# A change to a kernel

A Trainium2 kernel in raw Bass. Each change is traced through the code before it is run; then its result is given, and at the end why.

## The inputs

The reference program's inputs, by name, type and shape:

~~~text
x: float32 [4, 256, 256]
itok_BxS_13_99985: int32 [4, 256]
ctx_2048: float32 [4, 256, 256]
L0_attn_kv_k: float32 [32, 128, 256]
L0_attn_kv_v: float32 [32, 128, 256]
L0_attn_Wq: float32 [256, 256]
L0_attn_Wo: float32 [256, 256]
L0_ffn_gate_w: float32 [64, 256]
L0_ffn_w_gate_up: float32 [64, 352, 256]
L0_ffn_w_down: float32 [64, 256, 176]
L0_ffn_ws_gate_up: float32 [704, 256]
L0_ffn_ws_down: float32 [256, 352]
~~~

## The kernel

This version passes the check below. Parts that the changes do not touch are left out, as marked.

~~~python
import numpy as np
import concourse.bass as bass
from concourse import mybir
from contextlib import ExitStack
F32 = mybir.dt.float32
BF16 = mybir.dt.bfloat16
I32 = mybir.dt.int32
U32 = mybir.dt.uint32
ALU = mybir.AluOpType
ACT = mybir.ActivationFunctionType
AX = mybir.AxisListType
P = 128
T, D = 1024, 256
DC = D // P
QT = T // P
HEADS, HD = 16, 16
KV = 4096
# ... lines 18 to 24 stand in the diff
AHEAD = 3
HALF = 512
# ... lines 27 to 39 stand in the diff
    flat = oT[:, :, :].rearrange("p h t -> p (h t)")
    taken = [0]
    def early(*shape):
        size = int(np.prod(shape))
        view = flat[:, taken[0]:taken[0] + size]
        taken[0] += size
        if len(shape) > 1:
            view = view.rearrange("p (a n) -> p a n", a=shape[0])
        return view
    def early_bf16(*shape):
        size = int(np.prod(shape))
        view = flat[:, taken[0]:taken[0] + size // 2].bitcast(BF16)
        taken[0] += size // 2
        names = {2: ("p (a n) -> p a n", {"a": shape[0]}),
                 3: ("p (a b n) -> p a b n", {"a": shape[0], "b": shape[1] if len(shape) > 2 else 1})}
        return view.rearrange(names[len(shape)][0], **names[len(shape)][1])
    xT = early(DC, T)
# ... lines 57 to 71 stand in the diff
    mres2 = sb("mres2", [P, QT], F32)
    m3 = sb("m3", [P, QT, 3], BF16)
    ident = sb("ident_bf", [P, P], BF16)
    zero = sb("zero", [P, ZT * D], F32)
    Mb = pb("Mb", [P, 2, 1024])
    Sb = pb("Sb", [P, 2, HALF])
    Ob = pb("Ob", [P, 2, HALF])
    Qb = Mb[:, :, :].rearrange("p a (b n) -> p (a b) n", b=2)
# ... lines 80 to 86 stand in the diff
    s_kc = sem("s_kc")
    s_ks = sem("s_ks")
    s_kp = sem("s_kp")
    s_kpo = sem("s_kpo")
    s_qw = sem("s_qw")
    s_kw = [[sem(f"s_kw{c}{i}") for i in range(2)] for c in range(DC)]
    s_zero = sem("s_zero")
    s_zf = sem("s_zf")
    s_const = sem("s_const")
    s_stack = [sem(f"s_stack{b}") for b in range(RING)]
    s_vload = [sem(f"s_vload{b}") for b in range(2)]
    s_v = sem("s_v")
# ... lines 99 to 102 left out
    s_mt = sem("s_mt")
    s_qm = sem("s_qm")
    s_st = sem("s_st")
# ... lines 106 to 167 stand in the diff
                load_v(h + 1, (b + 1) % 2)
            if stack:
# ... lines 170 to 177 stand in the diff
                         ).then_inc(s_zf, 16)
        for h in range(1, RING):
            head(h, h, True, True)
        with sp.Fori(1, HEADS // RING - 1) as i:
            for b in range(RING):
                head(RING * i + b, b, True, True)
# ... lines 184 to 189 stand in the diff
        def link(ins):
# ... lines 191 to 217 stand in the diff
            link(nc.gpsimd.tensor_copy(part[:, 1, :], res[:, :]))
            nc.gpsimd.tensor_tensor(part[:, 2, :], res[:, :], part[:, 1, :], ALU.subtract).then_inc(s_kp, 1)
            pool.wait_ge(s_kp, i + 1)
        pad_v(1, 1, 1, False)
        for h in range(2, RING):
# ... lines 223 to 227 left out
    def _(act):
        for n in range(4):
            act.wait_ge(s_q, n + 1)
            nc.scalar.activation(qpart[:, n, 0, :], Qb[:, n, :], ACT.Copy).then_inc(s_qc, 1)
# ... lines 232 to 242 stand in the diff
            act.wait_ge(s_mt, h + 1)
            nc.scalar.activation(qstack[b][ROWS:ROWS + MROWS, :], Sb[ROWS:ROWS + MROWS, :, :]
                                 .rearrange("p a n -> p (a n)"), ACT.Copy).then_inc(s_qm, 1)
        def head(h, b, last):
            for n in range(STEPS):
                kt, half = n // 2, n % 2
# ... lines 249 to 262 stand in the diff
                head(RING * i + b, b, False)
        for h in range(HEADS - RING, HEADS):
            head(h, h % RING, h == HEADS - 1)
# ... lines 266 to 273 stand in the diff
            nc.vector.tensor_tensor(res, Qb[:, n, :], qpart[:, n, 0, :], ALU.subtract).then_inc(s_qs, 1)
            dve.wait_ge(s_qc, 2 * n + 2)
# ... lines 276 to 288 stand in the diff
        CHAIN = 5
        def maxima(h, first):
            for j in range(PAIRS):
                dve.wait_ge(s_mx, PAIRS * h + j + 1)
                nc.vector.tensor_reduce(mx4[:, j // 4, j % 4:j % 4 + 1], Mb[:, j % 2, :], AX.X,
                                        ALU.max).then_inc(s_mred, 1)
            dve.wait_ge(s_mred, PAIRS * (h + 1))
# ... lines 296 to 303 left out
            nc.vector.tensor_tensor(m3[:, :, 2], mres2[:, :], m3[:, :, 1], ALU.subtract).then_inc(s_m3, 1)
# ... lines 305 to 311 left out
    def _(pe):
        pe.wait_ge(s_x, 32)
        for n in range(4):
            c, half = n // 2, n % 2
# ... lines 316 to 319 left out
        def pair(h, b, j, prologue):
            if not (prologue and j < 2):
                pe.wait_ge(s_mred, PAIRS * h + j - 1)
            qt, kc = j // 4, j % 4
            for u in range(2):
                k0 = kc * 1024 + u * HALF
                last = nc.tensor.matmul(Mb[:, j % 2, u * HALF:(u + 1) * HALF], qstack[b][0:ROWS, qt * P:(qt + 1) * P],
                                        kstack[b][0:ROWS, k0:k0 + HALF], start=True, stop=True)
            last.then_inc(s_mx, 1)
        def max_rows(h):
            pe.wait_ge(s_m3, h + 1)
            for qt in range(QT):
# ... lines 332 to 398 stand in the diff
    std = sb("std", [P, QT], F32)
# ... lines 400 to 470 stand in the diff
        root(1)
        for qt in range(QT):
            act.wait_ge(s_tr, qt + 1)
            nc.scalar.activation(x1T[:, :, qt * P:(qt + 1) * P], banks[2 + qt % 2][:, 0, 0:D]
                                 .rearrange("p (c n) -> p c n", c=DC), ACT.Copy).then_inc(s_x1T, 1)
        for n in range(4 * E1):
            act.wait_ge(s_z, n + 1)
            if n >= 2:
                act.wait_ge(s_h, n - 1)
            nc.scalar.activation(silu[:, n % 2, :], banks[n % 4][:, 0, :], ACT.Silu).then_inc(s_si, 1)
        root(2)
    @block.vector
    def _(dve):
        order = [0]
        def link(ins):
# ... lines 486 to 502 stand in the diff
            nc.vector.tensor_scalar(var[:, :], mv[:, :, 1], EPS, None, ALU.add).then_inc(s_var, 1)
            dve.wait_ge(s_std, nth)
            link(nc.vector.reciprocal(rstd[:, :], std[:, :]))
# ... lines 506 to 554 stand in the diff
            for g in range(4):
                last = nc.tensor.matmul(banks[qt % 2][:, 0, 0:D], att[:, g, qt * P:(qt + 1) * P], woT[:, g, :],
# ... lines 557 to 573 stand in the diff
            if qt >= 2:
                pe.wait_ge(s_sum, QT + qt - 1)
            for e in range(E1):
# ... lines 577 to 580 left out
NE, FFN, TOPK = 64, 176, 6
FC = FFN // 2
SF = 2 * FFN
SFC = SF // FC
UNROLL = 4
# ... lines 586 to 604 stand in the diff
    scores = sb("scores", [P, QT, NE], F32)
    top = sb("top", [P, QT, 8], F32)
    topi = sb("topi", [P, QT, 8], U32)
# ... lines 608 to 616 left out
    base = sb("base", [P, NE], F32)
# ... lines 618 to 643 left out
    rstd = sb("rstd3", [P, QT], F32)
    A = [pb(f"A{b}", [P, HALF]) for b in range(2)]
    G = [pb(f"G{b}", [P, HALF]) for b in range(2)]
# ... lines 647 to 655 stand in the diff
    s_lg = sem("m_lg")
    s_sub = sem("m_sub")
# ... lines 658 to 670 left out
    s_st = sem("m_st")
# ... lines 672 to 687 left out
    s_var, s_std, s_y, s_out = sem("m_var"), sem("m_std"), sem("m_y"), sem("m_out")
# ... lines 689 to 700 left out
    def after(engine, s, value, n, first):
        if not (isinstance(n, int) and n < first):
# ... lines 703 to 711 stand in the diff
            sp.dma_start(wgu[r][:, :], a["wgu"][bass.ds(e, 1), :, :].rearrange("o p n -> p (o n)")).then_inc(s_w[r], 16)
            sp.dma_start(wd[r][:, :], a["wd"][bass.ds(e, 1), :, :].rearrange("o p n -> p (o n)")).then_inc(s_w[r], 16)
        def load_rows(n, r):
            sp.dma_start(xg[r][:, :], xs[bass.ds(n * P, P), :]).then_inc(s_xg[r], 16)
# ... lines 716 to 720 left out
        def step(n, r, last):
# ... lines 722 to 726 left out
            sp.dma_start(ys[bass.ds(n * P, P), :], yt[r][:, :]).then_inc(s_sto[r], 16)
        steps(sp, step)
        sp.wait_ge(s_y, QT)
        sp.dma_start(out, acc[:, :, :]).then_inc(s_out, 16)
# ... lines 731 to 754 stand in the diff
                                         None).then_inc(s_sc, 16)
        for r in range(UNROLL):
            pool.wait_ge(s_sto[r], 16 * ROUNDS)
        for n in range(PICKS):
            if n >= GRING:
                pool.wait_ge(s_acc, QT + n - GRING + 1)
            nc.gpsimd.indirect_dma_start(back[n % GRING][:, :], None, ys,
                                         bass.IndirectOffsetOnAxis(ap=slots[:, n:n + 1], axis=0)).then_inc(s_bk[n % GRING], 16)
    @block.scalar
    def _(act):
        for qt in range(QT):
            act.wait_ge(s_tr, qt + 1)
            nc.scalar.activation(x2T[:, :, qt * P:(qt + 1) * P], A[qt % 2][:, 0:D]
                                 .rearrange("p (c n) -> p c n", c=DC), ACT.Copy).then_inc(s_x2T, 1)
        act.wait_ge(s_sub, 1)
        nc.scalar.activation(scores[:, :, :], logits[:, :, :], ACT.Exp).then_inc(s_ex, 1)
        for qt in range(QT):
# ... lines 772 to 774 left out
            nc.scalar.activation(ssilu[:, :], G[0][:, 0:SF], ACT.Silu).then_inc(s_ss, 1)
            act.wait_ge(s_st, qt + 1)
            if qt >= 1:
                act.wait_ge(s_sy, qt)
            nc.scalar.activation(shidT[:, :], H[0][0:FC, :], ACT.Copy).then_inc(s_shT, 1)
        def move(n, b):
            act.wait_ge(s_tx, n + 1)
            after(act, s_gu, n - 1, n, 2)
            nc.scalar.activation(xgT[b][:, :], A[b][:, 0:D], ACT.Copy).then_inc(s_xT, 1)
# ... lines 784 to 796 left out
        act.wait_ge(s_var, 1)
        nc.scalar.activation(std[:, :], var[:, :], ACT.Sqrt).then_inc(s_std, 1)
    @block.vector
    def _(dve):
        order = [0]
        def link(ins):
            order[0] += 1
# ... lines 804 to 810 stand in the diff
        nc.vector.tensor_tensor(logits[:, :, :], lg, spread(red[:, 0, :]), ALU.subtract).then_inc(s_sub, 1)
        dve.wait_ge(s_ex, 1)
        link(nc.vector.tensor_reduce(red[:, 1, :], scores[:, :, :], AX.X, ALU.add))
        link(nc.vector.reciprocal(red[:, 2, :], red[:, 1, :]))
        link(nc.vector.tensor_tensor(scores[:, :, :], scores[:, :, :], spread(red[:, 2, :]), ALU.mult))
        for qt in range(QT):
# ... lines 817 to 848 left out
        nc.vector.tensor_scalar(past[:, :], iota[0:NE, 0:TILES], cend[:, 0:1], None, ALU.is_ge).then_inc(s_past, 1)
        dve.wait_ge(s_ow, 1)
        nc.vector.tensor_scalar(owner[:, :], H[0][0:1, P:P + TILES], float(NE - 1), None, ALU.min).then_inc(s_row, 1)
        for qt in range(QT):
            dve.wait_ge(s_ss, qt + 1)
            dve.wait_ge(s_sg, 2 * qt + 2)
            if qt >= 1:
                dve.wait_ge(s_st, qt)
            nc.vector.tensor_tensor(shid[:, :], G[1][:, 0:SF], ssilu[:, :], ALU.mult).then_inc(s_sh, 1)
            dve.wait_ge(s_sy, qt + 1)
            nc.vector.tensor_tensor(acc[:, qt, :], Y[0][:, 0:D], x2[:, qt, :], ALU.add).then_inc(s_acc, 1)
        def multiply(n, b):
            dve.wait_ge(s_si, n + 1)
            after(dve, s_th, n - 1, n, 2)
            nc.vector.tensor_tensor(hid[b][:, :], G[b][:, FFN:2 * FFN], silu[b][:, :], ALU.mult).then_inc(s_h, 1)
        multiply(0, 0)
        def step(n, r, last):
# ... lines 866 to 868 left out
            nc.vector.tensor_copy(hidT[b][:, :], H[b][0:FC, 0:2 * P]).then_inc(s_hT, 1)
# ... lines 870 to 873 left out
            nc.vector.tensor_copy(yt[r][:, :], Y[b][:, 0:D]).then_inc(s_yc, 1)
        steps(dve, step)
        for n in range(PICKS):
# ... lines 877 to 879 left out
            nc.vector.scalar_tensor_tensor(out=acc[:, qt, :], in0=back[n % GRING][:, :], scalar=wt[:, j, qt:qt + 1],
                                           in1=acc[:, qt, :], op0=ALU.mult, op1=ALU.add).then_inc(s_acc, 1)
        dve.wait_ge(s_acc, QT + PICKS)
        for qt in range(QT):
            link(nc.vector.bn_stats(stats[:, qt, :], acc[:, qt, :]))
            link(nc.vector.bn_aggr(mv[:, qt, :], stats[:, qt, :]))
        nc.vector.tensor_scalar(var[:, :], mv[:, :, 1], EPS, None, ALU.add).then_inc(s_var, 1)
        dve.wait_ge(s_std, 1)
        link(nc.vector.reciprocal(rstd[:, :], std[:, :]))
        for qt in range(QT):
            nc.vector.tensor_scalar(acc[:, qt, :], acc[:, qt, :], mv[:, qt, 0:1], rstd[:, qt:qt + 1], ALU.subtract,
# ... lines 891 to 897 stand in the diff
            for c in range(DC):
# ... lines 899 to 905 stand in the diff
                                        gateT[:, c, :], start=(c == 0), stop=(c == DC - 1))
        last.then_inc(s_lg, 1)
        pe.wait_ge(s_any, 1)
        for qt in range(QT):
# ... lines 910 to 918 left out
        nc.tensor.matmul(H[0][0:NE, 1:2], upto[:, :], ctilef[:, :], start=True, stop=True).then_inc(s_ce, 1)
        pe.wait_ge(s_past, 1)
        nc.tensor.matmul(H[0][0:1, P:P + TILES], onesf[0:NE, 0:1], past[:, :], start=True, stop=True).then_inc(s_ow, 1)
        pe.wait_ge(s_row, 1)
        for qt in range(QT):
# ... lines 924 to 935 left out
            last.then_inc(s_st, 1)
# ... lines 937 to 976 left out
            if not (last_round and r >= UNROLL - 2):
                turn_rows(n + 2, (r + 2) % UNROLL, b)
# ... lines 979 to 992 stand in the diff
    from concourse.bass_utils import run_bass_kernel_spmd as run
    chunks = lambda m: np.ascontiguousarray(m.reshape(-1, P, m.shape[1]).transpose(1, 0, 2))
    xs = np.asarray(x).reshape(T, D)
    wo = np.asarray(L0_attn_Wo).T.reshape(4, 4, HD, D)
# ... lines 997 to 1010 left out
    rows = lambda m, p: np.ascontiguousarray(m.transpose(0, 2, 1).reshape(m.shape[0], -1, p, m.shape[1])
# ... lines 1012 to 1024 left out
~~~

## The check

Each version is built for the chip and then run in the instruction-level simulator with its race detector on. The run must end, and the outputs must be finite and agree with the reference within bounds. A version can fail by a data race, a semaphore race, a deadlock, NaN or inf, wrong values, a read of memory that it has not written, or a refusal by the build. The simulator fills memory that was never written with NaN and refuses most reads of bytes that still belong to an earlier tile. The race detector takes semaphore waits and drains, with what follows from them, as order. Queue order serves between TensorE's matmuls and transposes, except in the row-tile case below; on another engine it does not order a compute instruction's write after an earlier compute instruction's read, whatever the distance. It also counts as data races, when nothing orders them, two engines on one PSUM bank and 32-partition quadrant, reads included; two matmuls from different row tiles of one tiling mode into one bank and quadrant; and two Pool instructions in which different Q7 cores both read or both write the same 16 partitions, the cores being counted from each operand's start partition. A wait on an engine's compute instruction covers its earlier compute instructions. Most reads of SBUF or PSUM bytes last written under another tensor's name are refused, padding included.

## Change 1, to the kernel above

~~~diff
--- before.py
+++ after.py
@@ -18,7 +18,8 @@
 KT = KV // P
 SCALE = 1.0 / 4.0
 EPS = 1e-5
-GROUPS = [(0, 0), (0, 1), (1, 0), (1, 1), (2, 0), (0, 2)]
+GROUPS = [(0, 0), (0, 1), (0, 2), (1, 0), (1, 1), (2, 0)]
+RUNS = [(0, 3), (1, 2), (2, 1)]
 ROWS = len(GROUPS) * HD
 MROWS = 3
 RING = 4
@@ -27,13 +28,14 @@
 PAIRS = QT * KV // 1024
 FIRST_PAIRS = 4
 STEPS = 2 * KT
+QUARTER = 256
 SG = KT // 4
-CH = 1024
+CHS = [1024, 512]
 ZT = 2
 E1 = 4
 F1 = 256
 VOCAB = 12500
-def attention(nc, ctx, a, oT, xs):
+def attention(nc, ctx, a, oT, keep, xs):
     sb = lambda name, shape, dt: ctx.enter_context(nc.sbuf_tensor(name, shape, dt))
     pb = lambda name, shape: ctx.enter_context(nc.psum_tensor(name, shape, F32))
     sem = lambda name: ctx.enter_context(nc.semaphore(name))
@@ -57,15 +59,15 @@
     wqT = early(DC, D)
     kstack = [sb(f"kstack{b}", [ROWS + MROWS, KV], BF16) for b in range(RING)]
     qstack = [sb(f"qstack{b}", [ROWS + MROWS, T], BF16) for b in range(RING)]
-    ksrc = [[early(CH) for i in range(2)], [sb(f"ksrc{i}", [P, CH], F32) for i in range(2)]]
-    kres = [[early(CH) for i in range(2)], [sb(f"kres{i}", [P, CH], F32) for i in range(2)]]
-    kpart = [[early_bf16(3, CH) for i in range(2)], [sb(f"kpart{i}", [P, 3, CH], BF16) for i in range(2)]]
+    ksrc = [[early(CHS[0]) for i in range(4)], [sb(f"ksrc{i}", [P, CHS[1]], F32) for i in range(2)]]
+    kres = [[early(CHS[0]) for i in range(2)], [sb(f"kres{i}", [P, CHS[1]], F32) for i in range(2)]]
+    kpart = [[early_bf16(3, CHS[0]) for i in range(2)], [sb(f"kpart{i}", [P, 3, CHS[1]], BF16) for i in range(2)]]
     qpart = early_bf16(4, 3, HALF)
     qres = kres[0][0]
     vstage = [sb(f"vstage{b}", [P, KT, HD], F32) for b in range(2)]
     vpad = [sb(f"vpad{b}", [P, KT, 32], F32) for b in range(2)]
-    ones = sb("ones", [P, KT, HD], F32)
     weights = sb("weights", [P, 2, 4, T], F32)
+    keep = dict(keep, ids=weights[:, 0, 0, :].bitcast(I32), idf=weights[:, 0, 1, :], ge=weights[:, 1, 0:3, :])
     mx4 = sb("mx4", [P, QT, 4], F32)
     mneg = sb("mneg", [P, QT], F32)
     mres = sb("mres", [P, QT], F32)
@@ -80,7 +82,7 @@
     kparts = nc.dram_tensor("kparts", [3, D, KV], BF16, kind="Internal").ap()
     qparts = nc.dram_tensor("qparts", [3, D, T], BF16, kind="Internal").ap()
     s_x = sem("s_x")
-    s_ksrc = [sem(f"s_ksrc{c}{i}") for c in range(DC) for i in range(2)]
+    s_ksrc = [[sem(f"s_ksrc{c}{i}") for i in range(len(ksrc[c]))] for c in range(DC)]
     s_q = sem("s_q")
     s_qc = sem("s_qc")
     s_qs = sem("s_qs")
@@ -106,62 +108,66 @@
     s_exp = sem("s_exp")
     s_pv = sem("s_pv")
     s_ot = sem("s_ot")
+    s_ids = sem("s_ids")
+    FREE = 8
     block = ctx.enter_context(nc.Block())
-    NCH = KV // CH
-    LOADED = 2 * len(GROUPS) * 16
+    LOADED = 2 * len(RUNS) * 16
+    NCHS = [KV // ch for ch in CHS]
     @block.sync
     def _(sp):
         def load_chunk(c, i):
-            if i >= 2:
-                if c == 0:
-                    sp.wait_ge(s_ks, 2 * (i - 1))
-                else:
-                    sp.wait_ge(s_kp, i - 1)
-            sp.dma_start(ksrc[c][i % 2][:, :], a["kT"][:, c, i * CH:(i + 1) * CH]).then_inc(s_ksrc[2 * c + i % 2], 16)
+            buffers = len(ksrc[c])
+            if i >= buffers:
+                sp.wait_ge(s_kp, i - buffers + 1)
+            sp.dma_start(ksrc[c][i % buffers][:, :], a["kT"][:, c, i * CHS[c]:(i + 1) * CHS[c]]
+                         ).then_inc(s_ksrc[c][i % buffers], 16)
         def store_chunk(c, i):
             if c == 0:
                 sp.wait_ge(s_ks, 2 * (i + 1))
             else:
                 sp.wait_ge(s_kp, i + 1)
-            for part in range(3):
-                sp.dma_start(kparts[part, c * P:(c + 1) * P, i * CH:(i + 1) * CH],
-                             kpart[c][i % 2][:, part, :]).then_inc(s_kw[c][i % 2], 16)
+            sp.dma_start(kparts[:, c * P:(c + 1) * P, i * CHS[c]:(i + 1) * CHS[c]].rearrange("a p n -> p a n"),
+                         kpart[c][i % 2][:, :, :]).then_inc(s_kw[c][i % 2], 16)
         def load_stack(h, b):
-            for g, (kp, qp) in enumerate(GROUPS):
-                rows = slice(g * HD, (g + 1) * HD)
-                sp.dma_start(kstack[b][rows, :], kparts[kp, bass.ds(h * HD, HD), :]).then_inc(s_stack[b], 16)
-                sp.dma_start(qstack[b][rows, :], qparts[qp, bass.ds(h * HD, HD), :]).then_inc(s_stack[b], 16)
+            row = 0
+            for part, n in RUNS:
+                rows = slice(row, row + n * HD)
+                sp.dma_start(kstack[b][rows, :].rearrange("(g d) n -> g d n", g=n),
+                             kparts[part:part + 1, bass.ds(h * HD, HD), :].broadcast_to([n, HD, KV])
+                             ).then_inc(s_stack[b], 16)
+                sp.dma_start(qstack[b][rows, :].rearrange("(g d) n -> g d n", g=n),
+                             qparts[0:n, bass.ds(h * HD, HD), :]).then_inc(s_stack[b], 16)
+                row += n * HD
         def load_v(h, b):
             sp.dma_start(vstage[b][:, :, :], a["v"][bass.ds(h, 1), :, :].rearrange("o p n -> p (o n)")
                          .rearrange("p (k d) -> p k d", k=KT)).then_inc(s_vload[b], 16)
         sp.dma_start(wqT[:, :, :], a["wqT"]).then_inc(s_x, 16)
         sp.dma_start(xT[:, :, :], a["xT"]).then_inc(s_x, 16)
-        for i in range(2):
+        for i in range(NCHS[0]):
             load_chunk(0, i)
-        for i in range(NCH):
-            if i + 2 < NCH:
-                load_chunk(0, i + 2)
-            store_chunk(0, i)
+        sp.dma_start(keep["ids"][:, :], a["ids"].rearrange("(o t) -> o t", o=1).broadcast_to([P, T])).then_inc(s_ids, 16)
         load_v(0, 0)
         for n in range(4):
             sp.wait_ge(s_qs, 2 * (n + 1))
             c, half = n // 2, n % 2
-            for part in range(3):
-                sp.dma_start(qparts[part, c * P:(c + 1) * P, half * HALF:(half + 1) * HALF],
-                             qpart[:, n, part, :]).then_inc(s_qw, 16)
-        sp.wait_ge(s_qw, 12 * 16)
+            sp.dma_start(qparts[:, c * P:(c + 1) * P, half * HALF:(half + 1) * HALF].rearrange("a p n -> p a n"),
+                         qpart[:, n, :, :]).then_inc(s_qw, 16)
+        for i in range(NCHS[0]):
+            store_chunk(0, i)
+        sp.wait_ge(s_qw, 4 * 16)
         for i in range(2):
-            sp.wait_ge(s_kw[0][i], 3 * 16 * (NCH // 2))
+            sp.wait_ge(s_kw[0][i], 16 * (NCHS[0] // 2))
         for h in range(AHEAD):
             load_stack(h, h)
         for i in range(2):
             load_chunk(1, i)
-        for i in range(NCH):
-            if i + 2 < NCH:
+        load_v(1, 1)
+        for i in range(NCHS[1]):
+            if i + 2 < NCHS[1]:
                 load_chunk(1, i + 2)
             store_chunk(1, i)
         for i in range(2):
-            sp.wait_ge(s_kw[1][i], 3 * 16 * (NCH // 2))
+            sp.wait_ge(s_kw[1][i], 16 * (NCHS[1] // 2))
         def head(h, b, stack, v):
             if v:
                 sp.wait_ge(s_v, h)
@@ -170,8 +176,9 @@
                 sp.wait_ge(s_st, h * STEPS)
                 sp.wait_ge(s_qm, h)
                 load_stack(h + AHEAD, (b + AHEAD) % RING)
-        load_v(1, 1)
         load_stack(AHEAD, AHEAD)
+        for name in ("x", "woT", "ctxT", "gateT", "swgu", "swd"):
+            sp.dma_start(keep[name], a[name]).then_inc(keep["s_ld"], 16)
         sp.wait_ge(s_zero, 1)
         for n in range(TILES // ZT):
             sp.dma_start(xs[n * ZT * P:(n + 1) * ZT * P, :].rearrange("(p r) d -> p (r d)", r=ZT), zero[:, :]
@@ -184,6 +191,7 @@
         for h in range(HEADS - RING, HEADS):
             head(h, h % RING, h + AHEAD < HEADS, h + 1 < HEADS)
         sp.wait_ge(s_zf, 16 * (TILES // ZT))
+        sp.wait_ge(keep["s_ld"], 6 * 16)
     @block.gpsimd
     def _(pool):
         order = [0]
@@ -191,27 +199,49 @@
             order[0] += 1
             ins.then_inc(s_kpo, 1)
             pool.wait_ge(s_kpo, order[0])
-        link(nc.gpsimd.memset(ident[:, :], 0.0))
-        link(nc.gpsimd.affine_select(out=ident[:, :], in_=ident[:, :], compare_op=ALU.not_equal, fill=1.0, base=0,
-                                     pattern=[[-1, P]], channel_multiplier=1))
-        pool.sem_inc(s_const, 1)
-        link(nc.gpsimd.memset(ones[:, :, :], 1.0))
+        def select(m, compare, base=0, pattern=None, fill=1.0):
+            link(nc.gpsimd.affine_select(out=m, in_=m, compare_op=compare, fill=fill, base=base,
+                                         pattern=pattern or [[-1, m.shape[1]]], channel_multiplier=1))
+        for m in (ident[:, :], keep["ident"], keep["pick"], keep["spread"], keep["before"], keep["upto"]):
+            link(nc.gpsimd.memset(m, 0.0))
+        select(ident[:, :], ALU.not_equal)
+        select(keep["ident"], ALU.not_equal)
+        for g in range(4):
+            select(keep["pick"], ALU.not_equal, base=-32 * g)
+        select(keep["spread"], ALU.not_equal, pattern=[[-1, HEADS], [0, 32]])
+        select(keep["before"], ALU.is_ge)
+        select(keep["upto"], ALU.is_gt)
+        link(nc.gpsimd.memset(keep["onesb"], 1.0))
+        link(nc.gpsimd.memset(keep["onesf"], 1.0))
+        link(nc.gpsimd.iota(keep["iota"], [[1, P]], base=0, channel_multiplier=0, allow_small_or_imprecise_dtypes=True))
         for b in range(2):
             link(nc.gpsimd.memset(vpad[b][:, :, HD:32], 0.0))
             link(nc.gpsimd.memset(vpad[b][:, :, HD:HD + 1], 1.0))
+        pool.wait_ge(s_zero, 1)
         def pad_v(h, b, nth, waits):
             pool.wait_ge(s_vload[b], 16 * nth)
             if waits:
-                pool.wait_ge(s_pv, 4 + (h - 1) * 2 * SG)
+                pool.wait_ge(s_pv, FREE + (h - 1) * 4 * SG)
                 pool.wait_ge(s_v, h)
-            nc.gpsimd.tensor_tensor(vpad[b][:, :, 0:HD], vstage[b][:, :, :], ones[:, :, :],
-                                    ALU.mult).then_inc(s_v, 1)
+            nc.gpsimd.tensor_tensor(vpad[b][:, :, 0:HD], vstage[b][:, :, :],
+                                    zero[:, :].rearrange("p (k d) -> p k d", k=KT), ALU.add).then_inc(s_v, 1)
         pad_v(0, 0, 1, False)
         pool.wait_ge(s_v, 1)
-        for i in range(NCH):
-            pool.wait_ge(s_ksrc[2 + i % 2], 16 * (i // 2 + 1))
+        pool.wait_ge(s_ids, 16)
+        link(nc.gpsimd.tensor_copy(keep["idf"], keep["ids"]))
+        for e in range(3):
+            link(nc.gpsimd.tensor_scalar(keep["ge"][:, e, :], keep["idf"], float((e + 1) * (VOCAB // E1)), None,
+                                         ALU.is_ge))
+        link(nc.gpsimd.tensor_scalar(keep["mask"][:, 0, :], keep["ge"][:, 0, :], -1.0, 1.0, ALU.mult, ALU.add))
+        for e in range(1, 3):
+            link(nc.gpsimd.tensor_tensor(keep["mask"][:, e, :], keep["ge"][:, e - 1, :], keep["ge"][:, e, :],
+                                         ALU.subtract))
+        link(nc.gpsimd.tensor_copy(keep["mask"][:, 3, :], keep["ge"][:, 2, :]))
+        pool.sem_inc(s_const, 1)
+        for i in range(NCHS[1]):
+            pool.wait_ge(s_ksrc[1][i % 2], 16 * (i // 2 + 1))
             if i >= 2:
-                pool.wait_ge(s_kw[1][i % 2], 48 * (i // 2))
+                pool.wait_ge(s_kw[1][i % 2], 16 * (i // 2))
             src, res, part = ksrc[1][i % 2], kres[1][i % 2], kpart[1][i % 2]
             link(nc.gpsimd.tensor_copy(part[:, 0, :], src[:, :]))
             link(nc.gpsimd.tensor_tensor(res[:, :], src[:, :], part[:, 0, :], ALU.subtract))
@@ -232,11 +262,11 @@
             act.wait_ge(s_qs, 2 * n + 1)
             nc.scalar.activation(qpart[:, n, 1, :], qres[:, (n % 2) * HALF:(n % 2 + 1) * HALF],
                                  ACT.Copy).then_inc(s_qc, 1)
-        for i in range(NCH):
-            act.wait_ge(s_ksrc[i % 2], 16 * (i // 2 + 1))
+        for i in range(NCHS[0]):
+            act.wait_ge(s_ksrc[0][i], 16)
             if i >= 2:
-                act.wait_ge(s_kw[0][i % 2], 48 * (i // 2))
-            nc.scalar.activation(kpart[0][i % 2][:, 0, :], ksrc[0][i % 2][:, :], ACT.Copy).then_inc(s_kc, 1)
+                act.wait_ge(s_kw[0][i % 2], 16 * (i // 2))
+            nc.scalar.activation(kpart[0][i % 2][:, 0, :], ksrc[0][i][:, :], ACT.Copy).then_inc(s_kc, 1)
             act.wait_ge(s_ks, 2 * i + 1)
             nc.scalar.activation(kpart[0][i % 2][:, 1, :], kres[0][i % 2][:, :], ACT.Copy).then_inc(s_kc, 1)
         def move_rows(h, b):
@@ -249,14 +279,15 @@
                 s = kt // 4
                 act.wait_ge(s_st, STEPS * h + n + 1)
                 if n % 8 < 2:
-                    act.wait_ge(s_pv, 2 * SG * h + 2 * s + half + 1)
+                    act.wait_ge(s_pv, FREE + 4 * SG * h + 4 * (s - 2) + 2 * half + 2)
                 nc.scalar.activation(weights[:, s % 2, kt % 4, half * HALF:(half + 1) * HALF], Sb[:, n % 2, :],
                                      ACT.Exp, scale=SCALE).then_inc(s_exp, 1)
             if not last:
                 move_rows(h + 1, (b + 1) % RING)
-            act.wait_ge(s_pv, 4 + 2 * SG * (h + 1))
-            nc.scalar.activation(oT[:, bass.ds(h, 1), :].rearrange("p o n -> p (o n)"),
-                                 Ob[:, :, :].rearrange("p a n -> p (a n)"), ACT.Copy).then_inc(s_ot, 1)
+            for half in range(2):
+                act.wait_ge(s_pv, FREE + 4 * SG * (h + 1) - 2 + 2 * half)
+                nc.scalar.activation(oT[:, bass.ds(h, 1), half * HALF:(half + 1) * HALF].rearrange("p o n -> p (o n)"),
+                                     Ob[:, half, :], ACT.Copy).then_inc(s_ot, 1)
         move_rows(0, 0)
         with act.Fori(0, HEADS // RING - 1) as i:
             for b in range(RING):
@@ -266,8 +297,6 @@
     @block.vector
     def _(dve):
         nc.vector.memset(zero[:, :], 0.0).then_inc(s_zero, 1)
-        for b in range(RING):
-            nc.vector.memset(kstack[b][ROWS:ROWS + MROWS, :], 1.0).then_inc(s_const, 1)
         for n in range(4):
             res = qres[:, (n % 2) * HALF:(n % 2 + 1) * HALF]
             dve.wait_ge(s_qc, 2 * n + 1)
@@ -276,13 +305,15 @@
             dve.wait_ge(s_qs, 2 * n + 1)
             nc.vector.tensor_tensor(qpart[:, n, 2, :], res, qpart[:, n, 1, :], ALU.subtract).then_inc(s_qs, 1)
         dve.wait_ge(s_qs, 8)
-        for i in range(NCH):
-            src, res, part = ksrc[0][i % 2], kres[0][i % 2], kpart[0][i % 2]
+        for i in range(NCHS[0]):
+            src, res, part = ksrc[0][i], kres[0][i % 2], kpart[0][i % 2]
             dve.wait_ge(s_kc, 2 * i + 1)
             nc.vector.tensor_tensor(res[:, :], src[:, :], part[:, 0, :], ALU.subtract).then_inc(s_ks, 1)
             dve.wait_ge(s_kc, 2 * i + 2)
             dve.wait_ge(s_ks, 2 * i + 1)
             nc.vector.tensor_tensor(part[:, 2, :], res[:, :], part[:, 1, :], ALU.subtract).then_inc(s_ks, 1)
+        for b in range(RING):
+            nc.vector.memset(kstack[b][ROWS:ROWS + MROWS, :], 1.0).then_inc(s_const, 1)
         def link(ins, count):
             ins.then_inc(s_mch, 1)
             dve.wait_ge(s_mch, count)
@@ -332,67 +363,68 @@
                 last = nc.tensor.matmul(Sb[ROWS:ROWS + MROWS, qt // 4, (qt % 4) * P:(qt % 4 + 1) * P], m3[:, qt, :],
                                         ident[:, :], start=True, stop=True)
             last.then_inc(s_mt, 1)
-        def weigh(h, b, s, half):
-            if s == 0 and half == 0:
+        def weigh(h, b, s, q):
+            half = q // 2
+            if s == 0:
                 pe.wait_ge(s_v, h + 1)
-                pe.wait_ge(s_ot, h + 1)
+                pe.wait_ge(s_ot, 2 * h + half + 1)
             pe.wait_ge(s_exp, STEPS * h + 8 * s + 7 + half)
             for g in range(4):
-                last = nc.tensor.matmul(Ob[32 * g:32 * g + 32, half, :], vpad[b % 2][:, 4 * s + g, :],
-                                        weights[:, s % 2, g, half * HALF:(half + 1) * HALF],
-                                        start=(s == 0), stop=(s == SG - 1))
+                last = nc.tensor.matmul(Ob[32 * g:32 * g + 32, half, (q % 2) * QUARTER:(q % 2 + 1) * QUARTER],
+                                        vpad[b % 2][:, 4 * s + g, :], weights[:, s % 2, g, q * QUARTER:(q + 1) * QUARTER],
+                                        start=(s == 0 and q % 2 == 0), stop=(s == SG - 1), skip_group_check=True)
             last.then_inc(s_pv, 1)
-        def head(h, b, last):
+        def head(h, b, nth, left):
             nb = (b + 1) % RING
-            for j in range(0 if last else FIRST_PAIRS):
-                pair(h + 1, nb, j, False)
             pe.wait_ge(s_qm, h + 1)
-            for n in range(STEPS):
-                kt, half = n // 2, n % 2
-                if n >= 2:
-                    pe.wait_ge(s_exp, STEPS * h + n - 1)
-                nc.tensor.matmul(Sb[:, n % 2, :], kstack[b][:, kt * P:(kt + 1) * P],
-                                 qstack[b][:, half * HALF:(half + 1) * HALF], start=True, stop=True).then_inc(s_st, 1)
-                if half == 1 and not last and kt + FIRST_PAIRS < PAIRS:
-                    pair(h + 1, nb, kt + FIRST_PAIRS, False)
-                if n % 4 == 3 and kt >= 4:
-                    weigh(h, b, kt // 4 - 1, kt % 4 // 2)
-            if not last:
+            for kt in range(KT):
+                for half in range(2):
+                    n = 2 * kt + half
+                    if n >= 2:
+                        pe.wait_ge(s_exp, STEPS * h + n - 1)
+                    nc.tensor.matmul(Sb[:, half, :], kstack[b][:, kt * P:(kt + 1) * P],
+                                     qstack[b][:, half * HALF:(half + 1) * HALF], start=True, stop=True
+                                     ).then_inc(s_st, 1)
+                    if half == 0 and left >= 1 and kt + FIRST_PAIRS < PAIRS:
+                        pair(h + 1, nb, kt + FIRST_PAIRS, False)
+                if kt >= 4:
+                    weigh(h, b, kt // 4 - 1, kt % 4)
+            b2 = (b + 2) % RING
+            if left >= 2:
+                pe.wait_ge(s_stack[b2], LOADED * (nth + (b + 2) // RING))
+                pair(h + 2, b2, 0, False)
+            if left >= 1:
                 pe.wait_ge(s_exp, STEPS * (h + 1))
                 max_rows(h + 1)
-            for half in range(2):
-                weigh(h, b, SG - 1, half)
-        pe.wait_ge(s_qs, 8)
+            for q in range(4):
+                weigh(h, b, SG - 1, q)
+                if left >= 2 and q != 2:
+                    pair(h + 2, b2, 1 + min(q, 2), False)
+        pe.wait_ge(s_qw, 4 * 16)
         pe.wait_ge(s_const, 1 + RING)
         pe.wait_ge(s_stack[0], LOADED)
         for j in range(PAIRS):
             pair(0, 0, j, True)
         max_rows(0)
-        pe.sem_inc(s_pv, 4)
-        pe.sem_inc(s_ot, 1)
+        pe.wait_ge(s_stack[1], LOADED)
+        for j in range(FIRST_PAIRS):
+            pair(1, 1, j, False)
+        pe.sem_inc(s_pv, FREE)
+        pe.sem_inc(s_ot, 2)
         with pe.Fori(0, HEADS // RING - 1) as i:
             for b in range(RING):
-                pe.wait_ge(s_stack[(b + 1) % RING], LOADED * (i + 1 + (b + 1) // RING))
-                head(RING * i + b, b, False)
+                head(RING * i + b, b, i + 1, 2)
         for h in range(HEADS - RING, HEADS):
-            if h + 1 < HEADS:
-                pe.wait_ge(s_stack[(h + 1) % RING], LOADED * ((h + 1) // RING + 1))
-            head(h, h % RING, h == HEADS - 1)
-def project_and_experts(nc, ctx, a, oT, x2):
+            head(h, h % RING, h // RING + 1, min(2, HEADS - 1 - h))
+def project_and_experts(nc, ctx, oT, keep):
     sb = lambda name, shape, dt: ctx.enter_context(nc.sbuf_tensor(name, shape, dt))
     sem = lambda name: ctx.enter_context(nc.semaphore(name))
     banks = [ctx.enter_context(nc.psum_tensor(f"bank{i}", [P, 2, HALF], F32)) for i in range(4)]
-    x = sb("x", [P, QT, D], F32)
-    woT = sb("woT", [P, 4, D], F32)
-    ctxT = sb("ctxT", [P, E1, DC, F1], F32)
-    ids = sb("ids", [P, T], I32)
-    idf = sb("idf", [P, T], F32)
-    ge = sb("ge", [P, 3, T], F32)
-    mask = sb("mask", [P, E1, T], F32)
-    ident = sb("ident", [P, P], F32)
-    pick = sb("pick", [P, 2, 32], F32)
+    x, woT, ctxT, mask, ident = (keep[n] for n in ("x", "woT", "ctxT", "mask", "ident"))
+    den = sb("den", [P, 4, P], F32)
+    rden = sb("rden", [P, P], F32)
+    rrow = sb("rrow", [HEADS, T], F32)
     att = sb("att", [P, 4, T], F32)
-    rden = sb("rden", [P, T], F32)
     stats = sb("stats", [P, QT, 6], F32)
     mv = sb("mv", [P, QT, 2], F32)
     var = sb("var", [P, QT], F32)
@@ -400,71 +432,58 @@
     rstd = sb("rstd", [P, QT], F32)
     x1 = sb("x1", [P, QT, D], F32)
     x1T = sb("x1T", [P, DC, T], F32)
-    xm = sb("xm", [P, 2, DC, T], F32)
     silu = sb("silu", [P, 2, HALF], F32)
     hid = oT[:, 0:E1 * 2, :].rearrange("p (e f) t -> p e f t", f=2)
-    s_ld = [sem(f"s_ld{i}") for i in range(4)]
-    s_c = sem("s_c")
-    s_po = sem("s_po")
-    s_mask = sem("s_mask")
+    xm = oT[:, E1 * 2:E1 * 4, :].rearrange("p (e c) t -> p e c t", c=DC)
+    s_den = sem("s_den")
+    s_rden = sem("s_rden")
+    s_rrow = sem("s_rrow")
     s_u = sem("s_u")
+    s_uc = sem("s_uc")
+    s_r = sem("s_r")
     s_dch = sem("s_dch")
     s_att = sem("s_att")
     s_proj = sem("s_proj")
+    s_sum = sem("s_sum")
+    s_var = sem("s_var")
+    s_std = sem("s_std")
     s_x1 = sem("s_x1")
     s_tr = sem("s_tr")
     s_x1T = sem("s_x1T")
-    s_xm = sem("s_xm")
+    s_xm = [sem("s_xmd"), sem("s_xmp")]
     s_z = sem("s_z")
     s_si = sem("s_si")
     s_h = sem("s_h")
     s_y = sem("s_y")
     s_x2 = sem("s_x2")
-    s_sum = sem("s_sum")
-    s_var = sem("s_var")
-    s_std = sem("s_std")
     block = ctx.enter_context(nc.Block())
+    SPREAD = T // P
+    def order_of_z():
+        for e in range(E1):
+            for half in range(2):
+                for f in range(2):
+                    yield e, half, f
     @block.sync
     def _(sp):
-        sp.dma_start(woT[:, :, :], a["woT"]).then_inc(s_ld[0], 16)
-        sp.dma_start(x[:, :, :], a["x"]).then_inc(s_ld[0], 16)
-        sp.dma_start(ids[:, :], a["ids"].rearrange("(o t) -> o t", o=1).partition_broadcast(P)
-                     if False else a["ids"].rearrange("(o t) -> o t", o=1).broadcast_to([P, T])).then_inc(s_ld[1], 16)
-        sp.dma_start(ctxT[:, :, :, :], a["ctxT"]).then_inc(s_ld[2], 16)
+        for g in range(4):
+            sp.dma_start(den[:, g, :], oT[32 * g + HD:32 * g + HD + 1, :, :]).then_inc(s_den, 16)
+        sp.wait_ge(s_rden, 1)
+        sp.dma_start(rrow[:, :].rearrange("h (c t) -> h c t", c=SPREAD), rden[:, :]).then_inc(s_rrow, 16)
     @block.gpsimd
     def _(pool):
-        order = [0]
-        def link(ins):
-            order[0] += 1
-            ins.then_inc(s_po, 1)
-            pool.wait_ge(s_po, order[0])
-        link(nc.gpsimd.memset(pick[:, :, :], 0.0))
-        for g in range(4):
-            link(nc.gpsimd.affine_select(out=pick[:, 0, :], in_=pick[:, 0, :], compare_op=ALU.not_equal, fill=1.0,
-                                         base=-32 * g, pattern=[[-1, 32]], channel_multiplier=1))
-            link(nc.gpsimd.affine_select(out=pick[:, 1, :], in_=pick[:, 1, :], compare_op=ALU.not_equal, fill=1.0,
-                                         base=-32 * g - HD, pattern=[[0, 32]], channel_multiplier=1))
-        link(nc.gpsimd.memset(ident[:, :], 0.0))
-        link(nc.gpsimd.affine_select(out=ident[:, :], in_=ident[:, :], compare_op=ALU.not_equal, fill=1.0, base=0,
-                                     pattern=[[-1, P]], channel_multiplier=1))
-        pool.sem_inc(s_c, 1)
-        pool.wait_ge(s_ld[1], 16)
-        link(nc.gpsimd.tensor_copy(idf[:, :], ids[:, :]))
-        for e in range(3):
-            link(nc.gpsimd.tensor_scalar(ge[:, e, :], idf[:, :], float((e + 1) * (VOCAB // E1)), None, ALU.is_ge))
-        link(nc.gpsimd.tensor_scalar(mask[:, 0, :], ge[:, 0, :], -1.0, 1.0, ALU.mult, ALU.add))
-        for e in range(1, 3):
-            link(nc.gpsimd.tensor_tensor(mask[:, e, :], ge[:, e - 1, :], ge[:, e, :], ALU.subtract))
-        link(nc.gpsimd.tensor_copy(mask[:, 3, :], ge[:, 2, :]))
-        pool.wait_ge(s_x1T, QT)
-        for e in range(E1):
-            if e >= 2:
-                pool.wait_ge(s_z, 4 * (e - 1))
-            for c in range(DC):
-                nc.gpsimd.tensor_tensor(xm[:, e % 2, c, :], x1T[:, c, :], mask[:, e, :], ALU.mult).then_inc(s_xm, 1)
-                pool.wait_ge(s_xm, DC * e + c + 1)
+        for qt in range(QT):
+            pool.wait_ge(s_x1T, qt + 1)
+            t = slice(qt * P, (qt + 1) * P)
+            for e in (2, 3):
+                m = mask[:, e, t].rearrange("p (o t) -> p o t", o=1).broadcast_to([P, DC, P])
+                nc.gpsimd.tensor_tensor(xm[:, e, :, t], x1T[:, :, t], m, ALU.mult).then_inc(s_xm[1], 1)
+                pool.wait_ge(s_xm[1], 2 * qt + e - 1)
     @block.scalar
     def _(act):
+        for g in range(4):
+            act.wait_ge(s_u, g + 1)
+            nc.scalar.activation(att[:, g, :], banks[g][:, :, :].rearrange("p a n -> p (a n)"), ACT.Copy
+                                 ).then_inc(s_uc, 1)
         def root(nth):
             act.wait_ge(s_var, nth)
             nc.scalar.activation(std[:, :], var[:, :], ACT.Sqrt).then_inc(s_std, 1)
@@ -486,17 +505,17 @@
             order[0] += 1
             ins.then_inc(s_dch, 1)
             dve.wait_ge(s_dch, order[0])
+        dve.wait_ge(s_den, 64)
+        link(nc.vector.tensor_tensor(den[:, 0:2, :], den[:, 0:2, :], den[:, 2:4, :], ALU.add))
+        link(nc.vector.tensor_tensor(den[:, 0, :], den[:, 0, :], den[:, 1, :], ALU.add))
+        nc.vector.reciprocal(rden[:, :], den[:, 0, :]).then_inc(s_rden, 1)
         for g in range(4):
-            dve.wait_ge(s_u, g + 1)
-            sums, dens = banks[g % 2 * 2], banks[g % 2 * 2 + 1]
-            link(nc.vector.reciprocal(rden[:, :], dens[:, :, :].rearrange("p a n -> p (a n)")))
-            nc.vector.tensor_tensor(att[:, g, :], sums[:, :, :].rearrange("p a n -> p (a n)"), rden[:, :],
+            dve.wait_ge(s_r, g + 1)
+            nc.vector.tensor_tensor(att[:, g, :], banks[g][:, :, :].rearrange("p a n -> p (a n)"), att[:, g, :],
                                     ALU.mult).then_inc(s_att, 1)
-            dve.wait_ge(s_att, g + 1)
-        def statistics(qt, bank, base):
+        def statistics(nth, qt, bank, base):
             nc.vector.tensor_tensor(base, bank, base, ALU.add).then_inc(s_sum, 1)
-            sums[0] += 1
-            dve.wait_ge(s_sum, sums[0])
+            dve.wait_ge(s_sum, nth)
             link(nc.vector.bn_stats(stats[:, qt, :], base))
             link(nc.vector.bn_aggr(mv[:, qt, :], stats[:, qt, :]))
         def deviations(nth):
@@ -506,49 +525,46 @@
         def normalise(qt, out, base, done):
             nc.vector.tensor_scalar(out, base, mv[:, qt, 0:1], rstd[:, qt:qt + 1], ALU.subtract,
                                     ALU.mult).then_inc(done, 1)
-        sums = [0]
-        dve.wait_ge(s_ld[0], 32)
         for qt in range(QT):
             dve.wait_ge(s_proj, qt + 1)
-            statistics(qt, banks[qt % 2][:, 0, 0:D], x[:, qt, :])
+            statistics(qt + 1, qt, banks[qt % 2][:, 0, 0:D], x[:, qt, :])
         deviations(1)
         for qt in range(QT):
             normalise(qt, x1[:, qt, :], x[:, qt, :], s_x1)
-        for n in range(4 * E1):
-            e, f, half = n // 4, n // 2 % 2, n % 2
+        for qt in range(QT):
+            dve.wait_ge(s_x1T, qt + 1)
+            t = slice(qt * P, (qt + 1) * P)
+            for e in (0, 1):
+                m = mask[:, e, t].rearrange("p (o t) -> p o t", o=1).broadcast_to([P, DC, P])
+                nc.vector.tensor_tensor(xm[:, e, :, t], x1T[:, :, t], m, ALU.mult).then_inc(s_xm[0], 1)
+        for n, (e, half, f) in enumerate(order_of_z()):
             dve.wait_ge(s_si, n + 1)
             nc.vector.tensor_tensor(hid[:, e, f, half * HALF:(half + 1) * HALF], banks[n % 4][:, 0, :],
                                     silu[:, n % 2, :], ALU.mult).then_inc(s_h, 1)
         dve.wait_ge(s_x1, QT)
         for qt in range(QT):
             dve.wait_ge(s_y, qt + 1)
-            statistics(qt, banks[qt % 2][:, 0, 0:D], x1[:, qt, :])
+            statistics(QT + qt + 1, qt, banks[qt % 2][:, 0, 0:D], x1[:, qt, :])
         deviations(2)
         for qt in range(QT):
-            normalise(qt, x2[:, qt, :], x1[:, qt, :], s_x2)
+            normalise(qt, x[:, qt, :], x1[:, qt, :], s_x2)
     @block.tensor
     def _(pe):
-        pe.wait_ge(s_c, 1)
         for g in range(4):
-            if g >= 2:
-                pe.wait_ge(s_att, g - 1)
-            for which in range(2):
-                for half in range(2):
-                    for q in range(4):
-                        last = nc.tensor.matmul(banks[g % 2 * 2 + which][32 * q:32 * q + 32, half, :],
-                                                pick[:, which, :], oT[:, 4 * g + q, half * HALF:(half + 1) * HALF],
-                                                start=True, stop=True)
+            for half in range(2):
+                for q in range(4):
+                    last = nc.tensor.matmul(banks[g][32 * q:32 * q + 32, half, :], keep["pick"],
+                                            oT[:, 4 * g + q, half * HALF:(half + 1) * HALF], start=True, stop=True)
             last.then_inc(s_u, 1)
-        pe.wait_ge(s_ld[0], 32)
+        pe.wait_ge(s_rrow, 16)
+        for g in range(4):
+            pe.wait_ge(s_uc, g + 1)
+            for half in range(2):
+                last = nc.tensor.matmul(banks[g][:, half, :], keep["spread"][:, 4 * g:4 * g + 4, :]
+                                        .rearrange("h q m -> h (q m)"), rrow[:, half * HALF:(half + 1) * HALF],
+                                        start=True, stop=True)
+            last.then_inc(s_r, 1)
         pe.wait_ge(s_att, 4)
-        def turn(qt):
-            pe.wait_ge(s_x1, qt + 1)
-            if qt >= 2:
-                pe.wait_ge(s_x1T, qt - 1)
-            for c in range(DC):
-                last = nc.tensor.transpose(banks[2 + qt % 2][:, 0, c * P:(c + 1) * P], x1[:, qt, c * P:(c + 1) * P],
-                                           ident[:, :])
-            last.then_inc(s_tr, 1)
         for qt in range(QT):
             if qt >= 2:
                 pe.wait_ge(s_sum, qt - 1)
@@ -557,17 +573,21 @@
                                         start=(g == 0), stop=(g == 3))
             last.then_inc(s_proj, 1)
         for qt in range(QT):
-            turn(qt)
-        pe.wait_ge(s_ld[2], 16)
+            pe.wait_ge(s_x1, qt + 1)
+            if qt >= 2:
+                pe.wait_ge(s_x1T, qt - 1)
+            for c in range(DC):
+                last = nc.tensor.transpose(banks[2 + qt % 2][:, 0, c * P:(c + 1) * P], x1[:, qt, c * P:(c + 1) * P],
+                                           ident)
+            last.then_inc(s_tr, 1)
         pe.wait_ge(s_x1T, QT)
-        for n in range(4 * E1):
-            e, f, half = n // 4, n // 2 % 2, n % 2
-            pe.wait_ge(s_xm, 2 * (e + 1))
+        for n, (e, half, f) in enumerate(order_of_z()):
+            pe.wait_ge(s_xm[e // 2], QT * (half + 1))
             if n >= 4:
                 pe.wait_ge(s_h, n - 3)
             for c in range(DC):
                 last = nc.tensor.matmul(banks[n % 4][:, 0, :], ctxT[:, e, c, f * P:(f + 1) * P],
-                                        xm[:, e % 2, c, half * HALF:(half + 1) * HALF], start=(c == 0), stop=(c == DC - 1))
+                                        xm[:, e, c, half * HALF:(half + 1) * HALF], start=(c == 0), stop=(c == DC - 1))
             last.then_inc(s_z, 1)
         pe.wait_ge(s_h, 4 * E1)
         for qt in range(QT):
@@ -586,19 +606,12 @@
 TILES = -(-((T * TOPK + NE * (P - 1)) // P) // UNROLL) * UNROLL
 PICKS = QT * TOPK
 GRING = 8
-def mixture(nc, ctx, a, x2, out, xs):
+def mixture(nc, ctx, a, keep, out, xs):
     sb = lambda name, shape, dt: ctx.enter_context(nc.sbuf_tensor(name, shape, dt))
     pb = lambda name, shape: ctx.enter_context(nc.psum_tensor(name, shape, F32))
     sem = lambda name: ctx.enter_context(nc.semaphore(name))
-    gateT = sb("gateT", [P, DC, NE], F32)
-    swgu = sb("swgu", [P, DC, 2 * SF], F32)
-    swd = sb("swd", [FC, SFC, D], F32)
-    ident = sb("ident3", [P, P], F32)
-    iota = sb("iota", [P, P], F32)
-    before = sb("before", [P, P], BF16)
-    upto = sb("upto", [NE, NE], F32)
-    onesb = sb("onesb", [P, P], BF16)
-    onesf = sb("onesf", [P, NE], F32)
+    x2, gateT, swgu, swd, ident, iota, before, upto, onesb, onesf = (keep[n] for n in (
+        "x", "gateT", "swgu", "swd", "ident", "iota", "before", "upto", "onesb", "onesf"))
     x2T = sb("x2T", [P, DC, T], F32)
     logits = sb("logits", [P, QT, NE], F32)
     red = sb("red", [P, 4, QT], F32)
@@ -647,9 +660,6 @@
     H = [pb(f"H{b}", [P, HALF]) for b in range(2)]
     Y = [pb(f"Y{b}", [P, HALF]) for b in range(2)]
     ys = nc.dram_tensor("ys", [TILES * P, D], F32, kind="Internal").ap()
-    s_ld = sem("m_ld")
-    s_c = sem("m_c")
-    s_po = sem("m_po")
     s_ch = sem("m_ch")
     s_tr = sem("m_tr")
     s_x2T = sem("m_x2T")
@@ -703,9 +713,6 @@
             engine.wait_ge(s, value)
     @block.sync
     def _(sp):
-        sp.dma_start(gateT[:, :, :], a["gateT"]).then_inc(s_ld, 16)
-        sp.dma_start(swgu[:, :, :], a["swgu"]).then_inc(s_ld, 16)
-        sp.dma_start(swd[:, :, :], a["swd"]).then_inc(s_ld, 16)
         sp.wait_ge(s_row, 1)
         def load_weights(n, r):
             e = sp.value_load(owner[0:1, bass.ds(n, 1)], min_val=0, max_val=NE - 1)
@@ -731,24 +738,6 @@
         sp.wait_ge(s_out, 16)
     @block.gpsimd
     def _(pool):
-        order = [0]
-        def link(ins):
-            order[0] += 1
-            ins.then_inc(s_po, 1)
-            pool.wait_ge(s_po, order[0])
-        def triangle(m, compare, value):
-            link(nc.gpsimd.affine_select(out=m, in_=m, compare_op=compare, fill=value, base=0,
-                                         pattern=[[-1, m.shape[1]]], channel_multiplier=1))
-        link(nc.gpsimd.memset(ident[:, :], 0.0))
-        triangle(ident[:, :], ALU.not_equal, 1.0)
-        link(nc.gpsimd.iota(iota[:, :], [[1, P]], base=0, channel_multiplier=0, allow_small_or_imprecise_dtypes=True))
-        link(nc.gpsimd.memset(before[:, :], 0.0))
-        triangle(before[:, :], ALU.is_ge, 1.0)
-        link(nc.gpsimd.memset(upto[:, :], 0.0))
-        triangle(upto[:, :], ALU.is_gt, 1.0)
-        link(nc.gpsimd.memset(onesb[:, :], 1.0))
-        link(nc.gpsimd.memset(onesf[:, :], 1.0))
-        pool.sem_inc(s_c, 1)
         pool.wait_ge(s_slot, 1)
         for n in range(PICKS):
             nc.gpsimd.indirect_dma_start(xs, bass.IndirectOffsetOnAxis(ap=slots[:, n:n + 1], axis=0), x2[:, n % QT, :],
@@ -804,7 +793,6 @@
             ins.then_inc(s_ch, 1)
             dve.wait_ge(s_ch, order[0])
         spread = lambda v: v.rearrange("p (q o) -> p q o", o=1).broadcast_to([P, QT, NE])
-        dve.wait_ge(s_c, 1)
         dve.wait_ge(s_lg, 1)
         lg = Y[0][:, :].rearrange("p (q e) -> p q e", e=NE)
         link(nc.vector.tensor_reduce(red[:, 0, :], lg, AX.X, ALU.max))
@@ -891,7 +879,6 @@
                                     ALU.mult).then_inc(s_y, 1)
     @block.tensor
     def _(pe):
-        pe.wait_ge(s_c, 1)
         for qt in range(QT):
             if qt >= 2:
                 pe.wait_ge(s_x2T, qt - 1)
@@ -899,7 +886,6 @@
                 last = nc.tensor.transpose(A[qt % 2][:, c * P:(c + 1) * P], x2[:, qt, c * P:(c + 1) * P], ident[:, :])
             last.then_inc(s_tr, 1)
         pe.wait_ge(s_x2T, QT)
-        pe.wait_ge(s_ld, 48)
         for qt in range(QT):
             for c in range(DC):
                 last = nc.tensor.matmul(Y[0][:, qt * NE:(qt + 1) * NE], x2T[:, c, qt * P:(qt + 1) * P],
@@ -979,14 +965,35 @@
         steps(pe, step)
 def program(nc, a, out):
     xs = nc.dram_tensor("xs", [TILES * P, D], F32, kind="Internal").ap()
-    with nc.sbuf_tensor("x2", [P, QT, D], F32) as x2:
+    with ExitStack() as whole:
+        def kept(name, shape, dt=F32):
+            t = whole.enter_context(nc.sbuf_tensor(name, shape, dt))
+            return t[tuple(slice(None) for _ in shape)]
+        keep = {
+            "x": kept("x", [P, QT, D]),
+            "woT": kept("woT", [P, 4, D]),
+            "ctxT": kept("ctxT", [P, E1, DC, F1]),
+            "mask": kept("mask", [P, E1, T], BF16),
+            "ident": kept("ident", [P, P]),
+            "pick": kept("pick", [P, 32]),
+            "spread": kept("spread", [HEADS, HEADS, 32]),
+            "gateT": kept("gateT", [P, DC, NE]),
+            "swgu": kept("swgu", [P, DC, 2 * SF]),
+            "swd": kept("swd", [FC, SFC, D]),
+            "iota": kept("iota", [P, P]),
+            "before": kept("before", [P, P], BF16),
+            "upto": kept("upto", [NE, NE]),
+            "onesb": kept("onesb", [P, P], BF16),
+            "onesf": kept("onesf", [P, NE]),
+            "s_ld": whole.enter_context(nc.semaphore("s_ld")),
+        }
         with nc.sbuf_tensor("oT", [P, HEADS, T], F32) as oT:
             with ExitStack() as ctx:
-                attention(nc, ctx, a, oT, xs)
+                attention(nc, ctx, a, oT, keep, xs)
             with ExitStack() as ctx:
-                project_and_experts(nc, ctx, a, oT, x2)
+                project_and_experts(nc, ctx, oT, keep)
         with ExitStack() as ctx:
-            mixture(nc, ctx, a, x2, out, xs)
+            mixture(nc, ctx, a, keep, out, xs)
 def kernel(x, itok_BxS_13_99985, ctx_2048, L0_attn_kv_k, L0_attn_kv_v, L0_attn_Wq, L0_attn_Wo, L0_ffn_gate_w,
            L0_ffn_w_gate_up, L0_ffn_w_down, L0_ffn_ws_gate_up, L0_ffn_ws_down):
     import concourse.bacc as bacc
~~~

### Trace

1. Hunks in order.
 - Constants: `GROUPS` reordered, `RUNS`, `QUARTER=256`, `CHS=[1024,512]`.
 - `attention` buffers: four `ksrc[0]`, smaller c=1 buffers, no `ones`; `ids/idf/ge` are views of `weights`.
 - Semaphores: `s_ksrc` nested, `s_ids`, `FREE=8`.
 - sync: merged part stores, run-wise `load_stack`, six `keep` loads on `s_ld`.
 - gpsimd: all constants and masks built here; `zero` replaces `ones`.
 - scalar/vector: new `s_pv` thresholds; `kstack` memsets moved later.
 - tensor: quarter `weigh`, pairs of head h+2 pulled forward.
 - `project_and_experts`: denominators by DMA (`den`, `rden`, `rrow`), `xm` inside `oT`, masks split over DVE and Pool, x2 written into `x`.
 - `mixture`: constants from `keep`, `s_c` and `s_ld` waits removed.
 - `program`: `keep` allocated for the whole kernel.

2. SBUF in attention, bytes per partition.
 - keep: 8192+4096+8192+8192+512+128+2048+512+5632+4096+512+4·256 = 43136. `oT` adds 65536.
 - Attention: stacks 32768+8192, c=1 buffers 4096+4096+6144, `vstage` 4096, `vpad` 8192, `weights` 32768, `zero` 2048, small ones 528, giving 102928.
 - Total 211600. The Trainium skill's SBUF page gives about 208 KiB usable, so about 1,200 remain and the 32-byte rounding fits.
 - Early carve in `oT`: 8192+2048+16384+8192+12288+12288 = 59392, under 65536.

3. K split, c=0. Four loads go out with no wait, since `i >= buffers` is never true. ACT waits `s_ksrc[0][i]` at 16. At i=2, ACT waits `s_kw[0][0]` 16, from the store of chunk 0, which waited `s_ks` 2. Does DVE overwrite `kres[0][0]` at i=2 while its own read at i=0 is unordered? It waits `s_kc` 5, which follows ACT's `s_kw` wait, which follows `s_ks` 2, the finished read. At i=0 `qres` is free by `dve.wait_ge(s_qs, 8)`. For c=1 there are eight chunks of 512: a reload waits `s_kp` i-1, a Pool write waits 16·(i//2), so each semaphore has one store in flight.

4. Can sync block now that q stores precede k stores? The q path needs only x, wq, PE, ACT and DVE. ACT's chunk 2 waits for store 0, which follows the q stores. No cycle. `s_qw` gets four increments of 16 and both readers wait 64, the whole sum.

5. `load_stack`. Runs (0,3),(1,2),(2,1) give rows (0,0),(0,1),(0,2),(1,0),(1,1),(2,0), matching `GROUPS`; six DMAs make `LOADED`=96. Does `kstack[b][rows, :].rearrange("(g d) n -> g d n", g=n)` address rightly? Its second dim steps one whole partition. The Trainium skill's DMA page warns that an SBUF-side pattern whose non-leading dim steps partitions builds but lands in that partition's row on silicon. Here g and d together are one unit-step range of 48 rows, so they could be folded for SBUF; the source's zero-step g cannot fold. The printed lines do not show how the pattern is lowered or how the simulator reads it. If taken flat, it is exact; if taken from dim 0 only, rows 1 to 15 stay unwritten. This remains the main open risk.

6. `weights` borrowed for `ids`, `idf`, `ge`. Could ACT's first exps overwrite `ids`, `idf` or `ge` while Pool reads them? Each Pool step is linked before `pool.sem_inc(s_const, 1)`; PE waits 1+RING, then `pe.sem_inc(s_pv, FREE)`; ACT's first waits are 8-8+2=2 and 4. Ordered, and under the one name `weights`.

7. Pool constants. All operands start at partition 0 and every instruction is linked, so cores do not cross. `spread` pattern p-h fills 1 on the diagonal; `pick` covers p=32g+j. `zero` is [P,512], viewed 32×16, after `pool.wait_ge(s_zero, 1)`; adding zero keeps V.

8. `weigh`. Per head 8 slices × 4 quarters = 32 increments. Exp at s waits FREE+32h+4(s-2)+2half+2, exactly the two quarters of slice s-2. For h=0, s=2: 10 and 12. At h=1, s=0: 34 and 36, the quarters of head 0, s=6. Does quarter 1 with `start=False` add stale PSUM? Quarter 0's start clears the whole bank on that quadrant and sets bits only on its own columns, so quarter 1 overwrites. Each g has its own quadrant and its own start.

9. `Ob` evacuation. Half 0 waits FREE+32(h+1)-2, after quarter 1; half 1 waits the full count. The halves lie in different banks. PE's s=0 waits `s_ot` 2h+half+1: 1 and 2 from the initial increment, then 3 and 4 from head 0's copies.

10. Pairs. Before the loop, pairs 0–3 of head 1; head h issues 4..31 of h+1 in kt 0..27, then 0 of h+2, then 1, 2, 3 at q=0, 1, 3. Pair (h+2,0) waits `s_mred` 32(h+2)-1, the reduction of pair 30, which frees `Mb[:,0]`. Stack wait: b=2 gives slot 0, `nth+1`; for h=2 that is 2·96, the load of head 4, which sync issues after `s_st` 64, head 0's scores. For h=13: slot 3, 4·96, head 15. h=14 has left 1, h=15 has 0. `max_rows(h+1)` needs `s_m3` from pairs already issued. Lines 296–303 are left out, so DVE's inner chain is not checked further.

11. Loads of `x`, `woT`, `ctxT` and the others: `sp.wait_ge(keep["s_ld"], 6 * 16)` is the full count, before the block ends. The removed `s_c` and `s_ld` waits are covered by that and by the linked Pool writes.

12. Denominators. `den[:, g, :]` (128×128) takes `oT[32g+16]` (1×16×1024): partition 8h+c. `rrow` as h c t returns it to [16,1024]. Counts agree at 16384; the shapes differ in rank, and whether the builder compares shapes is not shown. `s_den` waits 64 for four DMAs. `spread` broadcasts head 4g+q to rows 32q..32q+31. PE waits `s_uc` g+1 before overwriting `banks[g]`; DVE waits `s_r`.

13. `xm` lies in `oT` heads 8–15, written only after `s_x1T`, which follows the pick matmuls and, through `s_rrow`, the den DMAs. PE waits `s_xm[e//2]` 8 or 16, so half 0 has four tiles times two experts. The order e, half, f is the same in DVE and PE. Does the final write into `x` overtake DVE's reads? `dve.wait_ge(s_x1, QT)` closes it.

14. Counts, slots, banks and first writers agree throughout. What remains is the form of two DMA kinds: the partition-splitting `kstack`/`qstack` destinations and the differing shapes around `den` and `rrow`. A failure there would be a build refusal, or a read of unwritten stack rows. The riskiest new on-chip access, ACT's exp over the borrowed `weights`, is closed by `pe.wait_ge(s_const, 1 + RING)`. The forecast is a pass, with those DMA forms as the chief doubt.

Verdict before the run: it passes the check (chance of passing: 64 in 100).

### Result

The version was refused by the build.

~~~text
AssertionError: Cannot rearrange SBTensorHandle or PSumTensorHandle across different partitions
  line 992, in program: attention(nc, ctx, a, oT, keep, xs)
  line 116, in attention: @block.sync
  line 161, in _: load_stack(h, h)
  line 135, in load_stack: sp.dma_start(kstack[b][rows, :].rearrange("(g d) n -> g d n", g=n),
~~~

## Trying a fix

Steps 5 and 14 flagged it: line 135, reached from line 161, splits `kstack[b][rows, :]` into `(g d)`, across partitions; `qstack` repeats the slip. Each 16-row group needs its own unsplit destination, hence twelve DMAs and `LOADED` 192.

~~~diff
--- before.py
+++ after.py
@@ -112,5 +112,5 @@
     FREE = 8
     block = ctx.enter_context(nc.Block())
-    LOADED = 2 * len(RUNS) * 16
+    LOADED = 2 * len(GROUPS) * 16
     NCHS = [KV // ch for ch in CHS]
     @block.sync
@@ -132,11 +132,9 @@
             row = 0
             for part, n in RUNS:
-                rows = slice(row, row + n * HD)
-                sp.dma_start(kstack[b][rows, :].rearrange("(g d) n -> g d n", g=n),
-                             kparts[part:part + 1, bass.ds(h * HD, HD), :].broadcast_to([n, HD, KV])
-                             ).then_inc(s_stack[b], 16)
-                sp.dma_start(qstack[b][rows, :].rearrange("(g d) n -> g d n", g=n),
-                             qparts[0:n, bass.ds(h * HD, HD), :]).then_inc(s_stack[b], 16)
-                row += n * HD
+                for g in range(n):
+                    rows = slice(row, row + HD)
+                    sp.dma_start(kstack[b][rows, :], kparts[part, bass.ds(h * HD, HD), :]).then_inc(s_stack[b], 16)
+                    sp.dma_start(qstack[b][rows, :], qparts[g, bass.ds(h * HD, HD), :]).then_inc(s_stack[b], 16)
+                    row += HD
         def load_v(h, b):
             sp.dma_start(vstage[b][:, :, :], a["v"][bass.ds(h, 1), :, :].rearrange("o p n -> p (o n)")
~~~

Both stack destinations return to the two-dimensional form of the passing kernel, in the new group order, and every wait follows `LOADED`, now 192. No buffer grows. The refusal may have hidden another one: the `den` and `rrow` DMAs still pair shapes of different rank, and the new counters and borrowed buffers have not yet been run. That keeps the chance moderate. Chance of passing: 57 in 100.

The patched version passed the check.

The run confirms that dropping the two splits cures the fault for the check; the patched version was not run on a chip. It gives up six merged stack DMAs for twelve. "Each 16-row group needs its own unsplit destination" goes too far: the message forbids the split, not a plain range of several groups. The passing `den` and `rrow` lines show that ranks may differ. No printed line repeats the split.

## Why change 1 failed

The deciding rule is the builder's own: in raw Bass a rearrange of an SBUF or PSUM tensor handle may not split or regroup its partitions. The assertion comes while the sync block is traced, at the first stack load, before any schedule exists. The Trainium skill's DMA page says that such a blocked SBUF view builds and runs but mis-addresses; here the builder refuses the view itself.

Before the change each group had its own DMA into plain `kstack[b][rows, :]` or `qstack[b][rows, :]`, with no rearrange that could split the rows.

On a chip. The build refuses this version, so no program exists and nothing reaches a chip.

The trace in hindsight. Step 5 stopped at the right line but left it open as a risk. It noted that "Its second dim steps one whole partition", then offered only two readings, flat or from dim 0, and left out a refusal by the builder. Step 14 named "a build refusal" as a possible end and still forecast a pass. The printed code offered a contrast: the other printed rearranges of on-chip tensors, such as `"p h t -> p (h t)"` or `"h (c t) -> h c t"`, leave the leading dimension whole, and only the two in `load_stack` split it.

Step 5 also understates its own second reading. In the first run, with g alone as the partition dimension, rows 0, 16 and 32 would be named, so rows 17 to 31 and 33 to 47 would be missed as well as 1 to 15.

Step 12's doubt over shapes of different rank around `den` and `rrow` was no fault for this check: the patched version keeps those lines.

To carry over. When several DMAs are merged into one, check every rearrange on the SBUF side for a split of the leading (partition) dimension, because this builder refuses it. Shapes of different rank are another matter: the `den` and `rrow` DMAs passed here with equal element counts.
